# A change to a kernel

A Trainium2 kernel in raw Bass. Each change is traced through the code before it is run; then its result is given, and at the end why.

## The inputs

From the reference program:

~~~python
kernel_name = 'mk_adaln_d2_jaxref_r4_48ee40'
~~~

The reference program's inputs, by name, type and shape:

~~~text
L0_attn_x: float32 [4, 1024, 256]
L0_attn_w_qkv: float32 [768, 256]
L0_attn_w_conv1: float32 [256]
L0_ffn_Wr: float32 [48, 256]
L0_ffn_W1: float32 [48, 4, 256, 256]
L0_ffn_b1: float32 [48, 4, 256]
L0_ffn_W2: float32 [48, 4, 256, 64]
L0_ffn_b2: float32 [48, 4, 64]
L0_c: float32 [4, 256]
L0_wmod: float32 [256, 1536]
L1_attn_Wq: float32 [256, 16, 64]
L1_attn_Wk: float32 [256, 16, 64]
L1_attn_Wv: float32 [256, 16, 64]
L1_attn_Wo: float32 [16, 64, 256]
L1_attn_proj: float32 [64, 64]
L1_attn_W1: float32 [256, 1024]
L1_attn_b1: float32 [1024]
L1_attn_W2: float32 [1024, 256]
L1_attn_b2: float32 [256]
L1_attn_ln1_g: float32 [256]
L1_attn_ln1_b: float32 [256]
L1_attn_ln2_g: float32 [256]
L1_attn_ln2_b: float32 [256]
L1_ffn_W1: float32 [256, 1024]
L1_ffn_b1: float32 [1024]
L1_ffn_quantum_phases: float32 [1024]
L1_ffn_quantum_weights_real: float32 [1024]
L1_ffn_quantum_weights_imag: float32 [1024]
L1_ffn_W2: float32 [1024, 256]
L1_ffn_b2: float32 [256]
L1_c: float32 [4, 256]
L1_wmod: float32 [256, 1536]
~~~

## The kernel

This version passes the check below. Parts that the changes do not touch are left out, as marked.

~~~python
from contextlib import ExitStack
import concourse.bass as bass
from concourse import mybir
ALU = mybir.AluOpType
ACT = mybir.ActivationFunctionType
AX = mybir.AxisListType
F32 = mybir.dt.float32
F32R = mybir.dt.float32r
I32 = mybir.dt.int32
U32 = mybir.dt.uint32
P = 128
B, N, D = 4, 1024, 256
T = B * N
NT = T // P
TB = N // P
KD = D // P
G = 4
GT = G * P
NG = NT // G
E, S, M = 48, 4, 256
KS = D // S
# ... lines 22 to 26 left out
CF = DFF // P
# ... lines 28 to 32 left out
SA, CA, GA, SB, CB, GB = range(6)
# ... lines 34 to 36 left out
class Steps:
    def __init__(self, eng, sem, base=0):
        self.eng, self.sem, self.base, self.n = eng, sem, base, 0
# ... lines 40 to 44 left out
    def sync(self):
        self.eng.wait_ge(self.sem, self.base + self.n)
# ... lines 47 to 51 left out
class Maker:
    def __init__(self, nc, ctx):
        self.nc, self.ctx, self.signals = nc, ctx, []
    def sb(self, name, shape, dt=F32):
        return self.ctx.enter_context(self.nc.sbuf_tensor(name, shape, dt))
    def ps(self, name, shape, dt=F32):
        return self.ctx.enter_context(self.nc.psum_tensor(name, shape, dt))
    def sem(self, name):
        handle = self.nc.alloc_semaphore(name=name)
        self.signals.append(handle)
        return handle
# ... lines 63 to 66 left out
def layer_norm_stats(v, mv_spare, st, mv, var, tiles, x_tile, eps, var_ready):
# ... lines 68 to 74 left out
    v.eng.tensor_scalar(var[:, 0:tiles], mv[:, 0:tiles, 1], eps, None, ALU.add).then_inc(var_ready, 1)
def rsqrt_rows(pool, rstd, var, minus_half, tiles, rstd_ready):
    pool.tensor_tensor(rstd[:, 0:tiles], var[:, 0:tiles], minus_half[:, 0:tiles], ALU.pow).then_inc(rstd_ready, 1)
SHIFT_A, GAIN_A, SHIFT_B, GAIN_B = range(4)
FIRST_TILES, SECOND_TILES, FRONT_UPDATES = 2 * TB, 3 * TB // 2, 2 * G
def front(nc, mk, g, a):
    with ExitStack() as ctx:
# ... lines 82 to 94 left out
        dot, moved, coef, pair = t.sb("dot", [P, NT]), t.sb("moved", [P, NT]), t.sb("coef", [P, NT]), t.sb("pair", [P, 2, NT])
# ... lines 96 to 111 left out
        c_in, w_in, small_in, wmod_in = mk.sem("c_in"), mk.sem("w_in"), mk.sem("small_in"), [mk.sem("wmod_in0"), mk.sem("wmod_in1")]
# ... lines 113 to 137 left out
        with nc.Block() as block:
            @block.sync
            def _(sp):
# ... lines 141 to 143 left out
                weight = [a[f"L{l}_wmod"].rearrange("(k p) n -> p k n", p=P) for l in range(2)]
                sp.dma_start(wmod[:, 0, :, 0:2 * D], weight[0][:, :, 0:2 * D]).then_inc(wmod_in[0], 16)
                for b in range(B):
                    sp.dma_start(g.x[:, b * TB:(b + 1) * TB, :], source[b]).then_inc(x_in[b], 16)
                sp.dma_start(wmod[:, 0, :, 2 * D:], weight[0][:, :, 2 * D:]).then_inc(wmod_rest, 16)
                sp.dma_start(wmod[:, 1], weight[1]).then_inc(wmod_in[1], 16)
# ... lines 150 to 152 left out
                for s in (GA, GB):
                    sp.dma_start(mod[:, :, s, :], g.mod_dram[0].rearrange("b (s d) -> b s d", s=6)[:, s, :].partition_broadcast(P)).then_inc(gate_in, 16)
# ... lines 155 to 163 left out
            def _(act):
                act.dma_start(wqkv[:], a["L0_attn_w_qkv"].rearrange("(j p) c -> p j c", p=P)).then_inc(w_in, 16)
                act.dma_start(wconv[:], a["L0_attn_w_conv1"].rearrange("(j p) -> p j", p=P), allow_slow_non_contiguous=True).then_inc(w_in, 16)
# ... lines 167 to 169 left out
                act.activation(c_exp[:].rearrange("p l k b -> p (l k b)"), C_T, ACT.Exp, scale=-1.0).then_inc(c_exped, 1)
                act.wait_ge(w_turned, 1)
                for i in range(2):
                    act.activation(wT[:, i], wide[:, 2 * i:2 * i + 2, :], ACT.Copy).then_inc(w_copied, 1)
                for u in range(KD * FIRST_TILES // G):
                    n, k = u // KD, u % KD
                    act.wait_ge(x_turned, u + 1)
                    act.activation(xT[:, k, n * GT:(n + 1) * GT], ring[:, u % 2, :], ACT.Copy).then_inc(xT_ready, 1)
                def rows_of(l):
                    act.wait_ge(rows_done, l + 1)
                    act.activation(rows[:, l].rearrange("b s d -> b (s d)"), ring[0:B].rearrange("b i n -> b (i n)"), ACT.Copy).then_inc(rows_copied, 1)
                rows_of(0)
                act.wait_ge(mix_done, 1)
                act.activation(mix[:], mix_ps[0:B, 0:D], ACT.Copy).then_inc(mix_copied, 1)
# ... lines 184 to 189 left out
                act.activation(pair[:, 1, :], dot[:], ACT.Exp).then_inc(score_exp, 1)
                act.wait_ge(mix2_done, 1)
                act.activation(mix[:], mix_ps[0:B, 0:D], ACT.Copy).then_inc(mix_copied, 1)
                act.wait_ge(small_in, 32)
            @block.gpsimd
            def _(pool):
                pool.memset(g.ident[:], 0.0).then_inc(zeroed, 1)
# ... lines 197 to 373 left out
            def _(pe):
# ... lines 375 to 432 left out
                pe.wait_ge(w_in, 32)
# ... lines 434 to 462 left out
                sum_of(ALL, [pair[:].rearrange("p i n -> p (i n)")]).then_inc(all_done, 1)
# ... lines 464 to 474 left out
                for k in range(KD):
                    last = pe.transpose(ATTN[:, k * B:(k + 1) * B], keys[:, k * P:(k + 1) * P], g.ident[0:B, 0:B])
# ... lines 477 to 489 left out
                pe.transpose(PEAK_T, peak[:], g.ident[:]).then_inc(peak_turned, 1)
# ... lines 491 to 496 left out
                sum_of(ALL2, [pair[:].rearrange("p i n -> p (i n)")]).then_inc(all2_done, 1)
# ... lines 498 to 508 left out
RING = 8
TOP = 8
PHASES = 3
EP = E // PHASES
LISTS = P // EP
AHEAD, STARTS, ROUND_SLOTS, COUNTS_AT = 8, (0, 0, 12), (0, 4, 8), (0, 8, 24)
HALF = P // 2
FOLD_SLOT, ELU_SLOT, WAVE_SLOT = 3, 5, 7
def expert_choice(nc, mk, g, a):
    with ExitStack() as ctx:
# ... lines 519 to 525 stand in the diff
        lists = t.sb("lists", [P, PHASES, GT])
        h_dram = nc.dram_tensor("h_dram", (T, D), F32, kind="Internal").ap()
        sums = g.expert_sums
        w_in = [mk.sem(f"w_in{q}") for q in range(RING)]
        mod = g.modb[:].rearrange("p b (s d) -> p b s d", s=6)
# ... lines 531 to 537 stand in the diff
        w_raw = [flat(FOLD_SLOT + i).rearrange("p (k n) -> p k n", k=KD) for i in range(2)]
        w_elu = [flat(ELU_SLOT).rearrange("p (k n) -> p k n", k=KD), flat(ELU_SLOT + 1).rearrange("p (c n) -> p c n", c=CF)]
        w_wave = flat(WAVE_SLOT).rearrange("p (k n) -> p k n", k=KD)
        proj_in, fold_in, elu_w_in, wave_w_in = mk.sem("proj_in"), [mk.sem("fold_in0"), mk.sem("fold_in1")], mk.sem("elu_w_in"), mk.sem("wave_w_in")
        with ExitStack() as c3:
            t = Maker(nc, c3)
            stage = t.sb("logits_rows", [E, 2, GT])
            z, hg = t.sb("z", [P, 2, G, D]), t.sb("hg", [P, 2, G, D])
            hT = t.sb("hT", [P, 2, KD, GT])
            wrT = t.sb("wrT", [P, KD, E])
            st, mv, var, rstd, shift = (t.sb("st1", [P, G, 6]), t.sb("mv1", [P, 2, G, 2]), t.sb("var1", [P, 2, G]), t.sb("rstd1", [P, 2, G]),
                                        t.sb("shift1", [P, 2, G]))
            tp, lp, back = t.ps("tp1", [P, 2, KD, GT]), t.ps("lp1", [P, 2, GT]), t.ps("back1", [P, G, D])
# ... lines 551 to 556 left out
            with nc.Block() as block:
# ... lines 558 to 582 left out
                def _(dve):
# ... lines 584 to 596 left out
                    def logits_copy(n):
# ... lines 598 to 600 left out
                        dve.tensor_copy(stage[:, n % 2, :], lp[0:E, n % 2, :]).then_inc(logits_out, 1)
# ... lines 602 to 613 left out
                def _(act):
# ... lines 615 to 622 left out
                    def modulate(n):
# ... lines 624 to 626 left out
                        for k in range(KD):
                            last = act.activation(hT[:, n % 2, k, :], tp[:, n % 2, k, :], ACT.Identity,
                                                  scale=g.modT[:, GAIN_B, k, n // 2:n // 2 + 1], bias=g.modT[:, SHIFT_B, k, n // 2:n // 2 + 1])
                        last.then_inc(hT_ready, 1)
                    def load_ahead(n):
# ... lines 632 to 637 left out
                        if n == 4:
                            act.dma_start(w_wave, a["L1_ffn_W1"].rearrange("(k p) n -> p k n", p=P)).then_inc(wave_w_in, 16)
                    def rows(n):
# ... lines 641 to 643 left out
                        act.activation(hg[:, n % 2], back[:], ACT.Copy).then_inc(h_ready, 1)
                    act.wait_ge(wrT_done, 1)
                    act.activation(wrT[:], lp[:, 0, 0:KD * E].rearrange("p (k e) -> p k e", k=KD), ACT.Copy).then_inc(wrT_copied, 1)
                    act.activation(b1T[:].rearrange("p (i r) k -> p k i r", i=2),
                                   tp[:, 1, 0, 0:2 * 2 * 2 * E].rearrange("p (k i r) -> p k i r", k=KD, i=2),
                                   ACT.Copy).then_inc(wrT_copied, 1)
# ... lines 650 to 657 left out
                def _(pe):
                    for k in range(KD):
                        pe.transpose(lp[:, 0, k * E:(k + 1) * E], g.wr[:, k * P:(k + 1) * P], g.ident[0:E, 0:E])
                        for i in range(2):
                            last = pe.transpose(tp[:, 1, 0, (2 * k + i) * 2 * E:(2 * k + i + 1) * 2 * E],
                                                g.b1_rows[:, i, k::KD], g.ident[0:2 * E, 0:2 * E])
                    last.then_inc(wrT_done, 1)
                    pe.wait_ge(wrT_copied, 2)
                    def half_logits(n, c):
                        last = pe.matmul(lp[0:E, n % 2, :], wrT[:, c, :], hT[:, n % 2, c, :], start=(c == 0), stop=(c == KD - 1))
                        if c == KD - 1:
                            last.then_inc(logits_done, 1)
                    for n in range(NG):
# ... lines 671 to 673 left out
                        for c in range(KD):
                            for j in range(G):
                                last = pe.transpose(tp[:, n % 2, c, j * P:(j + 1) * P], z[:, n % 2, j, c * P:(c + 1) * P], g.ident[:])
# ... lines 677 to 682 left out
                        for j in range(G):
                            for c in range(KD):
                                last = pe.transpose(back[:, j, c * P:(c + 1) * P], hT[:, n % 2, c, j * P:(j + 1) * P], g.ident[:])
# ... lines 686 to 690 left out
        with ExitStack() as c2:
            t = Maker(nc, c2)
            XG, LEAD = 8, 5
            slot = t.sb("slot", [P, XG, 1], U32)
# ... lines 695 to 704 stand in the diff
            picks, topT, order, kept = t.sb("picks", [P, 2, HALF]), t.sb("topT", [P, HALF]), t.sb("order", [HALF, 2, P]), t.sb("kept", [HALF, P])
            edge_row, edge, stat, pos = t.sb("edge_row", [EP, 2]), t.sb("edge", [P, 2]), t.sb("stat", [P, 3]), t.sb("pos", [P, 7])
            off, shifts, bits_u, bits = t.sb("off", [P, 1], U32), t.sb("shifts", [P, 7], U32), t.sb("bits_u", [P, 7], U32), t.sb("bits", [P, 2, 7])
            rows_i, sign_i, sign = t.sb("rows_i", [P, 1], I32), t.sb("sign_i", [P, 1], I32), t.sb("list_sign", [P, 1])
# ... lines 709 to 717 left out
            GB_, DB_, N_, REM, OFF, ROOM, TAKEN = range(7)
            xg_in = [mk.sem(f"xg_in{q}") for q in range(XG)]
            slot_set, turned, xT_ready, up_done, gelu_done, down_done, y_ready = (
# ... lines 721 to 727 stand in the diff
            fold_out = [mk.sem("fold_out0"), mk.sem("fold_out1")]
            elu_consts, wave_consts, consts_out = mk.sem("elu_consts"), mk.sem("wave_consts_done"), mk.sem("consts_out")
# ... lines 730 to 736 left out
            with nc.Block() as block:
                @block.sync
# ... lines 739 to 744 stand in the diff
                    mod_columns = g.mod_dram[1].rearrange("b (s k p) -> s k p b", s=6, k=KD)
                    for k in range(KD):
                        sp.dma_start(g.gain_col[:, k, :], mod_columns[CB, k], allow_slow_non_contiguous=True).then_inc(cols_in, 16)
                        sp.dma_start(g.shift_col[:, k, :], mod_columns[SB, k], allow_slow_non_contiguous=True).then_inc(cols_in, 16)
# ... lines 749 to 753 left out
                    sp.dma_start(mod[:, :, 0:GB, :], g.mod_dram[1].rearrange("b (s d) -> b s d", s=6)[:, 0:GB, :].partition_broadcast(P)).then_inc(mod_in, 16)
# ... lines 755 to 759 left out
                    for e in range(E - RING):
                        sp.wait_ge(y_biased, e + 1)
                        load_expert(sp, e + RING, e % RING)
                    sp.wait_ge(mod_in, 16)
                @block.gpsimd
                def _(pool):
                    def carry_wait(n):
                        pool.wait_ge(carried, n)
                        pool.tensor_tensor(g.pool_spare[:], g.minus_half[:, 0:1], g.minus_half[:, 0:1],
                                           ALU.add).then_inc(carried, 1)
                    def gather(e):
# ... lines 771 to 777 left out
                        pool.indirect_dma_start(out=xg[:, e % XG, :], out_offset=None, in_=h_dram,
                                                in_offset=bass.IndirectOffsetOnAxis(ap=slot[:, e % XG], axis=0)).then_inc(xg_in[e % XG], 16)
                    steps = iter(range(1, 3 * E))
                    def carry():
                        carry_wait(next(steps))
                    def scatter(e):
                        pool.wait_ge(y_ready, e + 1 + 2)
                        carry()
                        pool.indirect_dma_start(out=sums[e % 2], out_offset=bass.IndirectOffsetOnAxis(ap=slot[:, e % XG], axis=0),
# ... lines 787 to 803 left out
                    pool.sem_inc(carried, 1)
                    pool.sem_inc(y_free, 2)
                    for e in range(LEAD):
                        gather(e)
                    for e in range(E):
                        scatter(e)
                        if e + LEAD < E:
                            gather(e + LEAD)
                        if e:
                            pool.wait_ge(added[(e - 1) % 2], 16 * ((e + 1) // 2))
                            pool.sem_inc(y_free, 1)
                    for done in added:
                        pool.wait_ge(done, 16 * (E // 2))
                @block.scalar
                def _(act):
                    def x_copy(e):
                        act.wait_ge(turned, e + 1)
                        act.activation(xT[:, e % 2], x_ps[:, e % 2, :].rearrange("p (k n) -> p k n", k=KD), ACT.Copy).then_inc(xT_ready, 1)
                    def gelu(e):
                        act.wait_ge(up_done, e + 1)
                        for s in range(S):
                            for c in range(KD):
                                last = act.activation(act_h[:, e % 2, s * KD + c, :], h_ps[:, e % 2, s * KD + c, :], ACT.Gelu,
# ... lines 827 to 835 stand in the diff
                    act.wait_ge(fold_turned, 1)
                    act.wait_ge(blank, 1)
                    for i in range(2):
                        rows = slice(i * DH, (i + 1) * DH)
                        last = act.activation(features[rows, i * MF:(i + 1) * MF], fold_ps[rows, 0:MF], ACT.Copy, scale=DN)
                    last.then_inc(fold_copied, 1)
                    for i in range(2):
                        act.wait_ge(fold_turned, i + 2)
                        act.activation(w_turned[:].rearrange("p c d -> p (c d)"), fold_ps, ACT.Copy).then_inc(fold_copied, 1)
                        act.wait_ge(fold_done, i + 1)
                        act.activation(w_raw[i].rearrange("p k n -> p (k n)"), fold_ps, ACT.Copy).then_inc(fold_ready, 1)
                        act.wait_ge(fold_ready, i + 1)
                        act.dma_start(g.folded[i].rearrange("(k p) n -> p k n", p=P), w_raw[i]).then_inc(fold_out[i], 16)
                    act.wait_ge(elu_consts, 1)
# ... lines 850 to 855 stand in the diff
                    x_copy(0)
                    x_copy(1)
                    gelu(0)
                    x_copy(2)
# ... lines 860 to 872 stand in the diff
                    def rounds(p, first, count):
                        for n in range(first, first + count):
                            cols = slice(n * TOP, (n + 1) * TOP)
                            v(dve.max(top[:, cols], lists[:, p, :]))
                            v(dve.max_index(at[:, cols], top[:, cols], lists[:, p, :]))
                            if n < CAP // TOP - 1:
                                v(dve.match_replace(lists[:, p, :], top[:, cols], lists[:, p, :], LOWEST))
                    def listed(p):
                        dve.sem_inc(found, 1)
                        v(dve.tensor_copy(at_f[:], at[:]))
                    def turn_back(p):
                        dve.wait_ge(top_turned, p + 1)
                        v(dve.tensor_copy(topT[:].rearrange("p (q e) -> p q e", e=EP), of_pair(pick_ps[:, 1, 0:P], 1)))
                        dve.sem_inc(topT_ready, 1)
                        v(dve.tensor_copy(kept[:], pick_ps[0:HALF, 0, 0:P]))
                    def sort(rows):
                        for i in range(7):
                            of, to = (order[0:rows, (i + x) % 2, :].rearrange("e (b i j) -> e b i j", i=2, j=P >> (i + 1)) for x in range(2))
                            v.mark(dve.tensor_tensor(to[:, :, 0, :], of[:, :, 0, :], of[:, :, 1, :], ALU.max))
                            v.mark(dve.tensor_tensor(to[:, :, 1, :], of[:, :, 0, :], of[:, :, 1, :], ALU.min))
                            v.sync()
                        dve.sem_inc(sorted_lists, 1)
                    def first_level(p):
                        dve.wait_ge(lists_sent, p + 1)
                        v(dve.tensor_tensor(order[:, 0, :], pick_ps[0:HALF, 1, P:2 * P], kept[:], ALU.max))
                        v(dve.tensor_scalar(order[:, 0, :], order[:, 0, :], sign[0:HALF, :], None, ALU.mult))
                        sort(HALF)
                    def next_level(p, i, rows):
                        dve.wait_ge(pairs_sent, 2 * p + i)
                        v(dve.tensor_copy(kept[0:rows, :], pick_ps[0:rows, 0, 0:P]))
                        v(dve.scalar_tensor_tensor(order[0:rows, 0, :], pick_ps[0:rows, 0, P:2 * P], -1.0, kept[0:rows, :], ALU.mult, ALU.max))
# ... lines 904 to 913 left out
                    def counts(p):
                        dve.wait_ge(edge_sent, p + 1)
                        v.mark(dve.tensor_copy(edge[:, 0:1], pick_ps[:, 0, 0:1]))
                        v.mark(dve.tensor_scalar(edge[:, 1:2], pick_ps[:, 0, 1:2], -1.0, None, ALU.mult))
# ... lines 918 to 922 left out
                    def placed(p):
# ... lines 924 to 927 left out
                        v.mark(dve.tensor_copy(pos[:, 0:3], pick_ps[:, 0, 4:7]))
                        v.mark(dve.tensor_scalar(col(REM), pick_ps[:, 0, 8:9], -1.0, float(CAP), ALU.mult, ALU.add))
# ... lines 930 to 937 left out
                        v.mark(dve.tensor_tensor(bits_u[:], off[:].to_broadcast([P, 7]), shifts[:], ALU.logical_shift_right))
# ... lines 939 to 956 left out
                    def indices(p):
                        dve.wait_ge(gathered, p + 1)
                        v(dve.tensor_copy(index[:, p * EP:(p + 1) * EP], pick_ps[:, 1, 0:EP]))
                        dve.sem_inc(indexed, 1)
                    def weights(p):
                        dve.wait_ge(weighed, p + 1)
                        v(dve.reciprocal(inv[:], pick_ps[:, 0, 32:32 + EP]))
                        v(dve.tensor_tensor(weight[:, p * EP:(p + 1) * EP], pick_ps[:, 0, 16:16 + EP], inv[:], ALU.mult))
# ... lines 965 to 971 stand in the diff
                    v(dve.memset(stat[:, 2:3], 1.0))
                    for i in range(2):
                        v(dve.tensor_copy(picks[:, i, :].rearrange("p (q e) -> p q e", e=EP), of_pair(g.ident[:], i)))
# ... lines 975 to 998 left out
                    for e in range(E):
# ... lines 1000 to 1032 left out
                def _(pe):
                    def turn_top(p):
                        pe.wait_ge(found, p + 1)
                        pe.wait_ge(picked, 1)
                        pe.matmul(pick_ps[0:HALF, 0, 0:P], picks[:, 0, :], top[:], start=True, stop=True)
                        pe.transpose(pick_ps[:, 1, 0:P], top[:], g.ident[:]).then_inc(top_turned, 1)
                    def send_lists(p):
                        pe.wait_ge(topT_ready, p + 1)
                        pe.matmul(pick_ps[0:HALF, 1, P:2 * P], topT[:], g.flip[:], start=True, stop=True).then_inc(lists_sent, 1)
                    def send_pairs(p, i, rows):
                        pe.wait_ge(sorted_lists, 2 * p + i)
                        for x in range(2):
                            last = pe.matmul(pick_ps[0:rows // 2, 0, x * P:(x + 1) * P], picks[0:rows, x, 0:rows // 2], order[0:rows, 1, :],
                                             start=True, stop=True)
                        last.then_inc(pairs_sent, 1)
                    def send_edge(p):
                        pe.wait_ge(edged, p + 1)
                        pe.matmul(pick_ps[:, 0, 0:2], same[0:EP, :], edge_row[:], start=True, stop=True).then_inc(edge_sent, 1)
                    def rank(p):
# ... lines 1052 to 1054 left out
                        pe.matmul(pick_ps[:, 0, 4:7], before[:], stat[:], start=True, stop=True)
                        pe.matmul(pick_ps[:, 0, 8:9], same[:], stat[:, 0:1], start=True, stop=True).then_inc(ranked, 1)
                    def join_indices(p):
                        pe.wait_ge(shifted, p + 1)
                        pe.matmul(pick_ps[:, 1, 0:EP], moved[:, 1, :], by_expert[:], start=True, stop=True).then_inc(gathered, 1)
                    def join_weights(p):
                        pe.wait_ge(valued, p + 1)
                        pe.matmul(pick_ps[:, 0, 16:16 + EP], moved_w[:, 1, :], by_expert[:], start=True, stop=True)
                        pe.matmul(pick_ps[:, 0, 32:32 + EP], g.ones[:], by_total[:], start=True, stop=True).then_inc(weighed, 1)
                    def turn(e):
                        pe.wait_ge(xg_in[e % XG], 16 * (e // XG + 1))
                        for k in range(KD):
# ... lines 1067 to 1073 stand in the diff
                                for k in range(KD):
                                    last = pe.matmul(h_ps[:, e % 2, s * KD + c, :], w1[:, e % RING, s, k, c::KD], xT[:, e % 2, k, :],
                                                     start=(k == 0), stop=(k == KD - 1))
                        last.then_inc(up_done, 1)
                    def down(e):
# ... lines 1079 to 1090 stand in the diff
                    folded_w = fold_ps.rearrange("p (k n) -> p k n", k=KD)
                    for i in range(2):
                        pe.wait_ge(fold_in[i], 16)
# ... lines 1094 to 1096 left out
                        for c in range(CH):
                            for k in range(KD):
                                last = pe.transpose(turned_w[:, c, k * P:(k + 1) * P], w_raw[i][:, k, c * P:(c + 1) * P], g.ident[:])
# ... lines 1100 to 1109 left out
                    for c in range(CF):
                        for k in range(KD):
                            pe.matmul(fold_ps[:, c:c + 1], w_elu[0][:, k, c * P:(c + 1) * P], g.ln1_col[:, 1, k:k + 1],
                                      start=(k == 0), stop=(k == KD - 1))
                    pe.wait_ge(w2_summed, CF - 1)
                    pe.matmul(fold_ps[:, 512:512 + D], g.ones[:], w2_part[:], start=True, stop=True).then_inc(elu_consts, 1)
# ... lines 1116 to 1123 stand in the diff
                    send_pairs(0, 1, HALF)
                    send_pairs(0, 2, 2 * EP)
                    send_edge(0)
# ... lines 1127 to 1130 left out
                    pe.wait_ge(consts_out, 1)
                    up(0)
                    turn(1)
                    for e in range(E):
                        if e + 1 < E:
# ... lines 1136 to 1141 stand in the diff
                            if e == COUNTS_AT[p] - 3:
                                send_lists(p)
                            if e == COUNTS_AT[p] - 2:
                                send_pairs(p, 1, HALF)
# ... lines 1146 to 1150 left out
                                rank(p)
                            if e == COUNTS_AT[p] + 3:
                                join_indices(p)
# ... lines 1154 to 1159 stand in the diff
TURN_STEP = G - 2
def split_products(pe, out, x, w, cols, start, stop):
    pe.matmul(out, x[0], w[0][:, cols], start=start, stop=False)
    pe.matmul(out, x[0], w[1][:, cols], start=False, stop=False)
    return pe.matmul(out, x[1], w[0][:, cols], start=False, stop=stop)
def project_tile(pe, out, hT, w, j):
    for half in range(2):
        cols = slice(half * 512, (half + 1) * 512)
        for k in range(KD):
            x = [part[:, k, j * P:(j + 1) * P] for part in hT]
            last = split_products(pe, out[:, cols], x, [part[:, k, :] for part in w], cols, k == 0, k == KD - 1)
# ... lines 1171 to 1182 left out
def performer_keys(nc, mk, g, a, f):
    use, order = key_ring_order()
    with ExitStack() as ctx:
# ... lines 1186 to 1194 left out
        acc, ring = t.ps("k_acc", [P, KD, HD]), t.ps("k_ring", [P, 2, HD])
# ... lines 1196 to 1199 left out
        w_in, w_high, w_low = mk.sem("kw_in"), mk.sem("kw_high"), mk.sem("kw_low")
# ... lines 1201 to 1204 left out
        peak_part, carried, peak_all, neg_ready, exp_done = (mk.sem("k_peak_part"), mk.sem("k_carried"), mk.sem("k_peak_all"),
# ... lines 1206 to 1211 left out
        with nc.Block() as block:
            @block.sync
            def _(sp):
# ... lines 1215 to 1225 left out
                sp.dma_start(raw[0], a["L1_attn_Wk"].rearrange("(k p) h d -> p k (h d)", p=P)).then_inc(w_in, 16)
                sp.dma_start(raw[1], f.folded[0].rearrange("(k p) n -> p k n", p=P)).then_inc(w_in, 16)
# ... lines 1228 to 1243 left out
            def _(pool):
# ... lines 1245 to 1247 left out
                def peak_of(n):
                    pool.wait_ge(peak_part, n + 1)
                    pool.tensor_tensor(g.pool_spare[:], tile_peak[:], tile_peak[:], ALU.add).then_inc(carried, 1)
                    pool.partition_all_reduce(g.pool_max[:], tile_peak[:], P, bass.bass_isa.ReduceOp.max).then_inc(peak_all, 1)
# ... lines 1252 to 1269 left out
            def _(dve):
# ... lines 1271 to 1284 left out
                def rows(n):
# ... lines 1286 to 1292 left out
                    dve.tensor_tensor(h, h, mod[:, b:b + 1, SA, :].to_broadcast([P, G, D]), ALU.add).then_inc(h_ready, 1)
# ... lines 1294 to 1304 left out
                def shift(i):
                    n, j = i // G, i % G
                    ps = slot(use["dash", i])
# ... lines 1308 to 1310 left out
                    dve.tensor_tensor(dash[:, n % 2, j, :].rearrange("p (h m) -> p h m", h=H), ps.rearrange("p (h m) -> p h m", h=H),
                                      half_diag[:, j, :].unsqueeze(2).to_broadcast([P, H, MF]), ALU.subtract).then_inc(shifted, 1)
# ... lines 1313 to 1389 left out
            def _(act):
# ... lines 1391 to 1399 left out
                def square(i):
# ... lines 1401 to 1403 left out
                    act.activation(squares[:, i % 2, :], slot(use["key", i]), ACT.Square, scale=0.5 ** 0.5 * DN).then_inc(squared, 1)
# ... lines 1405 to 1412 left out
                act.wait_ge(w_in, 32)
                for i in range(2):
                    act.activation(w[i][0][:], raw[i], ACT.Copy).then_inc(w_high, 1)
# ... lines 1416 to 1427 left out
                for i in range(2):
                    act.wait_ge(w_low, 2)
                    act.activation(w[i][0][:], next_raw[i], ACT.Copy).then_inc(w_high, 1)
            @block.tensor
            def _(pe):
# ... lines 1433 to 1454 left out
                def sums(n, j, k):
# ... lines 1456 to 1459 left out
                    for half in range(2):
                        cols = slice(half * 512, (half + 1) * 512)
# ... lines 1462 to 1465 left out
                def total(n):
# ... lines 1467 to 1469 left out
                    for half in range(2):
                        cols = slice(half * 512, (half + 1) * 512)
# ... lines 1472 to 1509 left out
def performer_queries(nc, mk, g, a, f):
    use, order = query_ring_order()
    with ExitStack() as ctx:
# ... lines 1513 to 1540 left out
        with nc.Block() as block:
            @block.sync
            def _(sp):
# ... lines 1544 to 1549 left out
                for b in range(B):
                    sp.dma_start(mod[:, b, SA, :], a["L1_attn_ln2_b"].partition_broadcast(P)).then_inc(ln2_b_in, 16)
                for n in (1, 0, 2):
                    load(n)
                sp.dma_start(mod[:, :, GB, :], g.mod_dram[1].rearrange("b (s d) -> b s d", s=6)[:, GB, :].partition_broadcast(P)).then_inc(gate_in, 16)
# ... lines 1555 to 1571 left out
            def _(dve):
# ... lines 1573 to 1586 left out
                def shift(i):
                    ps = by_head(slot(use["dash", i]))
# ... lines 1589 to 1635 left out
            def _(act):
                def turned_high(n):
                    act.wait_ge(turned, n)
                    act.activation(hT[0][:, n % 2], slot(use["turn", n]).rearrange("p (k n) -> p k n", k=KD), ACT.Copy).then_inc(turn_high, 1)
                def square(i):
# ... lines 1641 to 1643 left out
                    act.activation(squares, slot(use["query", i]), ACT.Square, scale=0.5 ** 0.5 * DN).then_inc(squared, 1)
# ... lines 1645 to 1647 left out
                def cross(i):
# ... lines 1649 to 1651 left out
                    act.activation(qnT[:, i % 2], turn_ps[:], ACT.Copy).then_inc(crossed_out, 1)
                def spread(b):
# ... lines 1654 to 1656 left out
                    act.activation(kv[DH:P, :, MF:P], shaped[DH:P, :, MF:P], ACT.Copy).then_inc(kv_ready, 1)
                def combined(b):
                    for half in range(2):
                        act.wait_ge(kv_out_done, 2 * b + half + 1)
                        act.activation(kv_out(b)[:, half * CH // 2:(half + 1) * CH // 2, :],
                                       slot(use["out", 2 * b + half]).rearrange("p (c d) -> p c d", c=CH // 2), ACT.Copy).then_inc(kv_out_ready, 1)
# ... lines 1663 to 1787 left out
def networks(nc, mk, g, a, y_dram, out):
# ... lines 1789 to 1791 left out
    use = ring_order()
# ... lines 1793 to 1796 left out
    with ExitStack() as ctx:
# ... lines 1798 to 1800 left out
        back, base = mod[:, :, SB, :], (mod[:, :, CB, :], mod[:, :, GA, :])
# ... lines 1802 to 1808 left out
        w2 = [(t.sb(f"ff_w2_hi{i}", [P, CF, D], F32R), t.sb(f"ff_w2_lo{i}", [P, CF, D], F32R)) for i in range(2)]
# ... lines 1810 to 1822 left out
        bank = lambda n, p: down[:, (PAIRS * n + p) % BANKS]
# ... lines 1824 to 1830 left out
        vec_in, b2_in = mk.sem("ff_vec_in"), mk.sem("ff_b2_in")
# ... lines 1832 to 1843 left out
        with nc.Block() as block:
            @block.sync
            def _(sp):
# ... lines 1847 to 1855 left out
                for i, name in enumerate(("ln1_g", "ln1_b", "b2", "ln2_g")):
                    sp.dma_start(vec[:, i, :], a[f"L1_attn_{name}"].partition_broadcast(P)).then_inc(vec_in, 16)
                sp.dma_start(b2[:, 0, :], a["L1_ffn_b2"].partition_broadcast(P)).then_inc(b2_in, 16)
# ... lines 1859 to 1872 left out
            def _(act):
                def weights_high(i):
                    act.wait_ge(raw_in, 16 * (i + 1))
                    act.activation(w1[i][0][:], raw[:], ACT.Copy).then_inc(high_done, 1)
                def weights2_high(i):
                    act.wait_ge(raw2_in, 16 * (i + 1))
                    act.activation(w2[i][0][:], raw2[:], ACT.Copy).then_inc(high2_done, 1)
                def high_part(m):
# ... lines 1881 to 1883 left out
                    act.activation(hid_hi[:, m % PARTS, :], hid[:, m % WHOLES, :], ACT.Copy).then_inc(part_high, 1)
# ... lines 1885 to 1892 left out
                def turned_high(n):
                    for i in range(KD):
                        scale = ln1_col[:, 0, i:i + 1] if is_elu(n) else gain_col[:, i, batch(n):batch(n) + 1]
                        act.wait_ge(full, turn_use(n, i) + 1)
                        act.activation(rowsT[0][:, n % 2, i, :], slot(turn_use(n, i)), ACT.Copy, scale=scale).then_inc(turn_high, 1)
# ... lines 1898 to 1922 left out
                for n in range(ITEMS):
                    if n == NG:
                        act.wait_ge(angles, 1)
                        act.activation(wav[:, SINE, :], part[:, 0, :], ACT.Sin, scale=FULL)
                        act.activation(wav[:, COSINE, :], part[:, 1, :], ACT.Sin, scale=FULL).then_inc(sines, 1)
# ... lines 1928 to 1954 left out
            def _(pool):
# ... lines 1956 to 1967 left out
                def shift_x(n):
# ... lines 1969 to 1971 left out
                    pool.tensor_tensor(x, x, b2_gate[:, batch(n):batch(n) + 1, :].to_broadcast([P, G, D]), ALU.add).then_inc(x_shifted, 1)
                def add_to_x(n, p):
# ... lines 1974 to 1976 left out
                    pool.tensor_tensor(x, x, back[:, 2 * p:2 * p + 2, :], ALU.add).then_inc(x_ready, 1)
                row_power(0)
                row_power(1)
                for n in range(ITEMS):
                    for c in range(CF):
                        low_part(n * CF + c)
                        if n == 0 and c == 5:
                            pool.wait_ge(b2_in, 16)
                            pool.tensor_tensor(b2_gate, gate, b2[:].to_broadcast([P, B, D]), ALU.mult).then_inc(b2_gated, 1)
# ... lines 1986 to 1998 left out
            def _(dve):
# ... lines 2000 to 2012 left out
                def turned_low(n):
                    for i in range(KD):
                        scale = ln1_col[:, 0, i:i + 1] if is_elu(n) else gain_col[:, i, batch(n):batch(n) + 1]
# ... lines 2016 to 2021 left out
                def weights2_low(i):
                    dve.wait_ge(high2_done, i + 1)
                    dve.tensor_tensor(w2[i][1][:], raw2[:], w2[i][0][:].bitcast(F32), ALU.subtract).then_inc(low2_done, 1)
# ... lines 2025 to 2186 left out
            def _(pe):
# ... lines 2188 to 2198 left out
                def up(n, c):
# ... lines 2200 to 2204 left out
                    for d in range(KD):
                        cols = slice(c * P, (c + 1) * P)
# ... lines 2207 to 2243 left out
        mk = Maker(nc, ctx)
# ... lines 2245 to 2247 left out
        g.ident, g.flip, g.ones = mk.sb("ident", [P, P]), mk.sb("flip", [P, P]), mk.sb("ones", [P, P])
# ... lines 2249 to 2251 left out
        g.gain_col, g.shift_col = mk.sb("ff_gain_col", [P, KD, B]), mk.sb("ff_shift_col", [P, KD, B])
# ... lines 2253 to 2285 left out
~~~

## The check

Each version is built for the chip and then run in the instruction-level simulator with its race detector on. The run must end, and the outputs must be finite and agree with the reference within bounds. A version can fail by a data race, a semaphore race, a deadlock, NaN or inf, wrong values, a read of memory that it has not written, or a refusal by the build. The simulator fills memory that was never written with NaN and refuses most reads of bytes that still belong to an earlier tile.

## Change 1, to the kernel above

~~~diff
--- before.py
+++ after.py
@@ -519,7 +519,7 @@
         t = Maker(nc, ctx)
         w1 = t.sb("w1", [P, RING, S, KD, M])
         w2 = t.sb("w2", [P, RING, S, KD, KS])
-        b2_rows = t.sb("b2_rows", [P, RING, D])
+        b2_rows, b2T = t.sb("b2_rows", [E, D]), t.sb("b2T", [P, KD, E])
         b1T = t.sb("b1T", [P, E * S, KD])
         index = t.sb("index", [P, E], U32)
         weight = t.sb("weight", [P, E])
@@ -531,7 +531,6 @@
         def load_expert(eng, e, q):
             eng.dma_start(w1[:, q], a["L0_ffn_W1"][bass.ds(e, 1)].rearrange("a s (p k) m -> p (a s) k m", k=KD)).then_inc(w_in[q], 16)
             eng.dma_start(w2[:, q], a["L0_ffn_W2"][bass.ds(e, 1)].rearrange("a s (p k) n -> p (a s) k n", k=KD)).then_inc(w_in[q], 16)
-            eng.dma_start(b2_rows[:, q, :], a["L0_ffn_b2"][bass.ds(e, 1)].rearrange("a s n -> (a s n)").partition_broadcast(P)).then_inc(w_in[q], 16)
         lists_in = [mk.sem("lists_in0"), mk.sem("lists_in1")]
         proj2 = t.sb("proj2", [MF, 2, DH])
         flat = lambda q: w1[:, q].rearrange("p s k m -> p (s k m)")
@@ -695,10 +694,11 @@
             xg = t.sb("xg", [P, XG, D])
             xT = t.sb("xT", [P, 2, KD, P])
             act_h = t.sb("act_h", [P, 2, S * KD, P])
-            y, biased_y = t.sb("y", [P, 2, D]), t.sb("biased_y", [P, 2, D])
+            y, yT = t.sb("y", [P, 2, D]), t.sb("yT", [P, 2, KD, P])
             x_ps = t.ps("x_ps", [P, 2, D])
             h_ps = t.ps("h_ps", [P, 2, S * KD, P])
-            y_ps = t.ps("y_ps", [P, 2, D])
+            both_ps = t.ps("y_ps", [P, 2, D])
+            yT_ps, y_ps = both_ps[:, 0].rearrange("p (k n) -> p k n", k=KD), both_ps[:, 1]
             pick_ps = t.ps("pick_ps", [P, 2, 512])
             fold_ps = h_ps[:].rearrange("p q c n -> p (q c n)")
             top, at, at_f = t.sb("top", [P, CAP]), t.sb("at", [P, CAP], U32), t.sb("at_f", [P, CAP])
@@ -721,7 +721,8 @@
                 mk.sem("slot_set"), mk.sem("xg_turned"), mk.sem("xT_ready"), mk.sem("up_done"),
                 mk.sem("gelu_done"), mk.sem("down_done"), mk.sem("y_ready"))
             added = [mk.sem("added_even"), mk.sem("added_odd")]
-            carried, y_free, y_biased = mk.sem("pool_carried"), mk.sem("y_free"), mk.sem("y_biased")
+            carried, y_free, y_biased, y_back = mk.sem("pool_carried"), mk.sem("y_free"), mk.sem("y_biased"), mk.sem("y_back")
+            b2_in = mk.sem("b2_in")
             mod_in, cols_in, w2_summed = mk.sem("mod1_in"), mk.sem("cols_in"), mk.sem("w2_summed")
             fold_turned, fold_copied, fold_done, fold_ready, blank = (
                 mk.sem("fold_turned"), mk.sem("fold_copied"), mk.sem("fold_done"), mk.sem("fold_ready"), mk.sem("features_blank"))
@@ -739,6 +740,7 @@
                 def _(sp):
                     for e in range(FOLD_SLOT):
                         load_expert(sp, e, e)
+                    sp.dma_start(b2_rows[:], a["L0_ffn_b2"].rearrange("e s n -> e (s n)")).then_inc(b2_in, 16)
                     sp.dma_start(g.b1_elu[:], columns(a["L1_attn_b1"]), allow_slow_non_contiguous=True).then_inc(cols_in, 16)
                     for i, name in enumerate(("ln1_g", "ln1_b")):
                         sp.dma_start(g.ln1_col[:, i, :], columns(a[f"L1_attn_{name}"]), allow_slow_non_contiguous=True).then_inc(cols_in, 16)
@@ -827,9 +829,9 @@
                                                       bias=b1T[:, e * S + s, c:c + 1])
                         last.then_inc(gelu_done, 1)
                     def weigh(e):
-                        act.wait_ge(y_biased, e + 1)
+                        act.wait_ge(y_back, e + 1)
                         act.wait_ge(y_free, e + 1)
-                        act.activation(y[:, e % 2, :], biased_y[:, e % 2, :], ACT.Copy, scale=weight[:, e:e + 1]).then_inc(y_ready, 1)
+                        act.activation(y[:, e % 2, :], y_ps, ACT.Copy, scale=weight[:, e:e + 1]).then_inc(y_ready, 1)
                     def exps(p):
                         act.wait_ge(edge_ready, p + 1)
                         act.activation(ex[:], top[:], ACT.Exp, bias=edge[:, 1:2]).then_inc(top_exp, 1)
@@ -850,6 +852,7 @@
                     act.activation(g.elu_const[:], fold_ps[:, 0:CF], ACT.Copy)
                     act.activation(g.w2_sum[:], fold_ps[:, 512:512 + D], ACT.Copy)
                     act.wait_ge(wave_consts, 1)
+                    act.activation(b2T[:], fold_ps[:, 1536:1536 + KD * E].rearrange("p (k e) -> p k e", k=KD), ACT.Copy)
                     act.activation(g.wave_const[:].rearrange("p c b -> p (c b)"), fold_ps[:, 1024:1024 + CF * B], ACT.Copy).then_inc(consts_out, 1)
                     exps(0)
                     act.sem_inc(y_ready, 2)
@@ -860,13 +863,15 @@
                     for e in range(E):
                         if e + 1 < E:
                             gelu(e + 1)
-                        weigh(e)
+                        if e:
+                            weigh(e - 1)
                         if e + 3 < E:
                             x_copy(e + 3)
                         if e == COUNTS_AT[1]:
                             exps(1)
                         if e == COUNTS_AT[2]:
                             exps(2)
+                    weigh(E - 1)
                 @block.vector
                 def _(dve):
                     v = Steps(dve, own)
@@ -965,7 +970,9 @@
                     def add(e):
                         dve.wait_ge(down_done, e + 1)
                         dve.wait_ge(y_ready, e + 1)
-                        dve.tensor_tensor(biased_y[:, e % 2, :], y_ps[:, e % 2, :], b2_rows[:, e % RING, :], ALU.add).then_inc(y_biased, 1)
+                        if e == 0:
+                            dve.wait_ge(consts_out, 1)
+                        dve.tensor_tensor(yT[:, e % 2], yT_ps, b2T[:, :, e:e + 1].to_broadcast([P, KD, P]), ALU.add).then_inc(y_biased, 1)
                     v(dve.tensor_reduce(by_expert[:], g.ident[:].rearrange("p (n e) -> p e n", e=EP), AX.X, ALU.add))
                     v(dve.tensor_copy(same[:].rearrange("p (n e) -> p n e", e=EP), by_expert[:].unsqueeze(1).to_broadcast([P, LISTS, EP])))
                     dve.sem_inc(same_ready, 1)
@@ -1067,7 +1074,7 @@
                             last = pe.transpose(x_ps[:, e % 2, k * P:(k + 1) * P], xg[:, e % XG, k::KD], g.ident[:])
                         last.then_inc(turned, 1)
                     def up(e):
-                        pe.wait_ge(w_in[e % RING], 48 * (e // RING + 1))
+                        pe.wait_ge(w_in[e % RING], 32 * (e // RING + 1))
                         pe.wait_ge(xT_ready, e + 1)
                         for s in range(S):
                             for c in range(KD):
@@ -1079,12 +1086,19 @@
                         pe.wait_ge(gelu_done, e + 1)
                         if e:
                             pe.wait_ge(y_biased, e)
-                        for s in range(S):
-                            cols = slice(s * KS, (s + 1) * KS)
+                        for pair in range(S // 2):
                             for c in range(KD):
-                                last = pe.matmul(y_ps[:, e % 2, cols], act_h[:, e % 2, s * KD + c, :], w2[:, e % RING, s, c, :],
-                                                 start=(c == 0), stop=(c == KD - 1))
+                                for i in range(2):
+                                    s = 2 * pair + i
+                                    last = pe.matmul(yT_ps[i * KS:(i + 1) * KS, pair, :], w2[:, e % RING, s, c, :], act_h[:, e % 2, s * KD + c, :],
+                                                     start=(c == 0), stop=(c == KD - 1))
                         last.then_inc(down_done, 1)
+                    def back(e):
+                        pe.wait_ge(y_biased, e + 1)
+                        pe.wait_ge(y_ready, e + 2)
+                        for k in range(KD):
+                            last = pe.transpose(y_ps[:, k * P:(k + 1) * P], yT[:, e % 2, k, :], g.ident[:])
+                        last.then_inc(y_back, 1)
                     pe.wait_ge(proj_in, 32)
                     pe.transpose(fold_ps[:, 0:MF], proj2[:].rearrange("m i d -> m (i d)"), g.ident[0:MF, 0:MF]).then_inc(fold_turned, 1)
                     turned_w = fold_ps.rearrange("p (c d) -> p c d", c=CH)
@@ -1116,8 +1130,11 @@
                     pe.wait_ge(wave_w_in, 16)
                     for c in range(CF):
                         for k in range(KD):
-                            last = pe.matmul(fold_ps[:, 1024 + c * B:1024 + (c + 1) * B], w_wave[:, k, c * P:(c + 1) * P], g.shift_col[:, k, :],
-                                             start=(k == 0), stop=(k == KD - 1))
+                            pe.matmul(fold_ps[:, 1024 + c * B:1024 + (c + 1) * B], w_wave[:, k, c * P:(c + 1) * P], g.shift_col[:, k, :],
+                                      start=(k == 0), stop=(k == KD - 1))
+                    pe.wait_ge(b2_in, 16)
+                    for k in range(KD):
+                        last = pe.transpose(fold_ps[:, 1536 + k * E:1536 + (k + 1) * E], b2_rows[:, k * P:(k + 1) * P], g.ident[0:E, 0:E])
                     last.then_inc(wave_consts, 1)
                     turn_top(0)
                     send_lists(0)
@@ -1136,6 +1153,8 @@
                             up(e + 1)
                         if e + 2 < E:
                             turn(e + 2)
+                        if e:
+                            back(e - 1)
                         for p in range(1, PHASES):
                             if e == COUNTS_AT[p] - 4:
                                 turn_top(p)
@@ -1154,6 +1173,7 @@
                             if e == COUNTS_AT[p] + 5:
                                 join_weights(p)
                         down(e)
+                    back(E - 1)
         mk.clear_signals()
 KV_RING = 3
 Q_AHEAD = 2
~~~

### Trace

1. The diff, in its order.
 - `b2_rows` changes from [P, RING, D] to [E, D] = [48, 256], and `b2T` [128, 2, 48] is new.
 - `load_expert` loses its third DMA, so each load adds 32 to `w_in[q]` instead of 48.
 - `biased_y` goes and `yT` [P, 2, KD, P] comes. The "y_ps" tensor becomes `both_ps`, viewed as `yT_ps` (first half) and `y_ps` (second half).
 - Semaphores `y_back` and `b2_in` are new. SP loads `b2_rows` once.
 - `weigh(e)` waits on `y_back` and reads PSUM `y_ps`.
 - ACT copies `b2T` from `fold_ps[:, 1536:1632]`. Its loop calls `weigh(e - 1)`, with `weigh(E - 1)` at the end.
 - DVE `add` writes `yT` from `yT_ps` plus `b2T`, after `consts_out` for e = 0.
 - `up` waits for multiples of 32. `down` makes transposed output with w2 as the stationary operand. `back(e)` is new.
 - PE transposes b2 before `wave_consts`, and calls `back(e - 1)` before `down(e)`.

2. Space. `b2_rows` was 8 × 256 × 4 = 8192 bytes per partition. It is now 1024, plus 384 for `b2T`. `yT` is 2048 bytes, as `biased_y` was. SBUF use shrinks. PSUM in this scope is x_ps 2 KiB, h_ps 2·8·128·4 = 8 KiB, both_ps 2 KiB, pick_ps 4 KiB: 16 KiB, all eight banks. Every size is a whole number of banks, so `both_ps` fills exactly one bank, and both `yT_ps` and `y_ps` lie in it.

3. Weight semaphores. Does 32 match? Two DMAs of 16 per load, and `up(e)` waits 32·(e//8 + 1): e = 0 gives 32, e = 8 gives 64, e = 47 gives 192 after six loads. The refill of slot e % 8 waits on `y_biased >= e + 1`, which follows `down_done` and so the last w2 read. The counts agree.

4. The b2 route. SP's DMA fills `b2_rows`, and PE waits `b2_in >= 16` before transposing [48, 128] into [128, 48] at columns 1536 + 48k. Those columns end at 1632, inside the fourth h_ps bank. `last.then_inc(wave_consts, 1)` now sits on the later transpose, and PE completes matmuls in order, so the wave columns are covered too. ACT copies `b2T` before the instruction that raises `consts_out`, and the ACT queue is FIFO. DVE waits for that at e = 0, and PE waits for it before `up(0)` reuses h_ps. The new reads have a writer under the right name.

5. Values. In `down`, s = 2·pair + i puts output column n of split s at partition 64·i + n of `yT_ps[:, pair]`. That is feature 128·pair + 64·i + n, which is b2 transposed block k = pair. The operands are [128, 64] stationary and [128, 128] moving; the output is [64, 128] starting at partition 0 or 64, which are legal column tiles. The arithmetic still gives weight·(y + b2).

6. Accumulation bits. Groups i = 0 and i = 1 are open together: starts at c = 0 for both, then c = 1 for both. Does the second start clear the first group's bits? The Trainium skill's PSUM page limits the clearing to the bank and the quadrants written. Group 0 is quadrants 0–1 and group 1 is quadrants 2–3, so they do not meet. Pair 1 starts only after pair 0 has finished; clearing bits leaves its data alone.

7. Could the new order deadlock? `y_ready` starts at 2 by `act.sem_inc(y_ready, 2)`, and `weigh(e)` makes it e + 3. `back(0)` waits for 2: met. `back(1)` waits for 3, after `weigh(0)`, which ACT reaches in its trip 1 once `back(0)` has run in PE's trip 1. `back(47)` waits for 49, which is `weigh(46)`; ACT runs that in trip 47 before the final `weigh(47)`. `up(e + 1)` needs `x_copy(e + 1)`, which ACT did in trip e − 2 after `weigh(e - 3)`. There is no cycle in the printed lines.

8. SBUF reuse of `yT`. `add(e)` overwrites slot e % 2, last read by `back(e - 2)`. It waits `down_done >= e + 1`, and `down(e)` follows `back(e - 1)` on PE, where matmuls complete in order. That closes it.

9. The shared bank of `both_ps`. Three engines touch it: PE writes in `down` and `back`, DVE reads in `add`, ACT reads in `weigh`. Is each cross-engine pair ordered?
 - `back(e)` against `add(e)`: `pe.wait_ge(y_biased, e + 1)` orders them.
 - `back(e)` against `weigh(e - 1)`: `pe.wait_ge(y_ready, e + 2)` orders them.
 - `down(e)` against `add(e - 1)`: `pe.wait_ge(y_biased, e)` orders them.
 - `down(e)` against `weigh(e - 1)` remains.

10. Trip e = 1. PE runs `back(0)` and raises `y_back` to 1. It then runs `down(1)`, which waits only `gelu_done >= 2` and `y_biased >= 1`. `gelu(1)` was issued in ACT's trip 0, before any `weigh`; `add(0)` was already required by `back(0)`. ACT in trip 1 runs `gelu(2)` and then `weigh(0)`, released by `y_back >= 1`, which reads `both_ps[:, 1]` on all 128 partitions. Nothing makes `down(1)` wait for `y_ready >= 3`, and nothing makes `weigh(0)` wait for `down(1)`. A TensorE write and a ScalarE read of one bank and all four quadrants are therefore unordered.

11. Middle trip e = 20: `back(19)` waits `y_ready >= 21`, which is `weigh(18)`. `down(20)` then runs with `weigh(19)` still free to run. Last, `down(47)` against `weigh(46)` is the same; only `back(47)` is free of it, since no `down` follows. The bytes differ (first half against second), but the skill's PSUM page puts collisions at bank × quadrant whatever the columns, with no hardware stall.

12. Does `add` add a second pair? `add(1)` waits `down_done >= 2` and `y_ready >= 2`, already met by the initial 2. `weigh(0)` raises it to 3, so the DVE read of `yT_ps` is also unordered with the ACT read of `y_ps` in the same bank. The old code had no ACT reader there, since `weigh` read `biased_y` in SBUF.

13. Timing: `gelu(2)` may delay `weigh(0)` past `down(1)` on some schedules, but then `add(1)` runs near it. Only delays, not waits, would keep the engines apart.

14. Weighing. Counts, shapes, bits and values close. The finding is the single bank behind `yT_ps` and `y_ps`: ACT's `weigh(e - 1)` has no order against PE's `down(e)` or DVE's `add(e)`, first at e = 1 and then on every trip. The forecast is a PSUM bank conflict, reported as a data race. The remaining doubt is whether the detector reports disjoint columns of one bank.

Verdict before the run: it fails with a data race (chance of passing: 13 in 100).

### Result

The version failed with a data race.

~~~text
PsumBankConflict: PSUM bank conflict (core 0): Activation READ(y_ps) and the earlier PE WRITE(y_ps) both use PSUM bank 5, partitions 0-31, and nothing orders them: the earlier instruction is PE instruction #542 and engine Activation is only synchronized with PE instructions through #535.
Prior Instruction I-4254 :  PE Matmult out=[dt.float32@y_ps_set+128:[[512, 64], [1, 128]]] in=[dt.float32@act_h_set+1664:[[2048, 128], [1, 128]], dt.float32@w2_set+832:[[4096, 128], [1, 64]]] start_tensor_calc=False stop_tensor_calc=True tile_size=(128, 64) tile_position=(0, 0) 
Current Instruction I-2401 : ACT Activation wait:S[y_free]>=1 out=[dt.float32@y_set:[[512, 128], [1, 256]]] in=[dt.float32@y_ps_set+256:[[512, 128], [1, 256]], 0, dt.float32@weight_set:[[48, 128], [1, 1]], 0] func=ActivationFunctionType.Copy  update:S[y_ready]++1
~~~

## Trying a fix

Step 10 found it: the ACT read waits `y_free` >= 1, so it is `weigh(0)`; the prior PE write's offsets, `act_h` 1664 and `w2` 832, give e = 1, s = 2, c = 1, in `down(1)`. `down(e)` needs a wait for `weigh(e - 1)`, `y_ready` >= e + 2; bank 5 has no spare neighbour.

~~~diff
--- before.py
+++ after.py
@@ -1087,4 +1087,5 @@
                         if e:
                             pe.wait_ge(y_biased, e)
+                            pe.wait_ge(y_ready, e + 2)
                         for pair in range(S // 2):
                             for c in range(KD):
~~~

`y_ready` starts at 2 and `weigh(e - 1)` makes it e + 2, so `down(e)` follows that read, and `add(e)` follows it through `down_done`. The new risk is a deadlock: `weigh(e - 1)` needs `back(e - 1)`, `up(e + 1)` and `turn(e + 2)`, all before `down(e)` on PE. `exps(1)` and `exps(2)` rest on left-out DVE lines, which likely run early enough. Tensor sizes stay unchanged. Chance of passing: 88 in 100.

The patched version passed the check.

The run confirms that the added wait removes the reported conflict and that nothing deadlocks, which the forecast had left to a guess at left-out DVE lines. The patched version was not run on a chip. The wait cures the fault and keeps the whole change. It gives up the overlap of `down(e)` with `weigh(e - 1)`. Two separate banks would keep that overlap, but step 2 counts all eight as allocated.

## Why change 1 failed

The rule that decides the case comes from the message and from the Trainium skill's PSUM page: two engines must be ordered per bank × quadrant, disjoint columns included. Before the change `weigh` read `biased_y` in SBUF, so ACT did not read that bank. A chip could therefore raise a collision and return wrong reads (not run).

The trace in hindsight. The verdict's forecast of a data race was right, by the real cause. Steps 10 and 11 decided it, and both hold. The doubt in step 14 is settled: the checker does report disjoint columns of one bank. Step 12's second pair, `add(1)` against `weigh(0)`, stands in the code but was not reported. In the patched version the same wait closes it, since `add(e)` waits for `down_done` and `down(e)` now follows `weigh(e - 1)`. Step 13's timing remark is a guess that the verdict did not need.

To carry over. When a change gives one PSUM tensor a second role that another engine reads or writes, work out which banks its views occupy. Then check that every two accesses by different engines to one bank and quadrant are ordered, by a wait or by a chain of waits, even when their columns are disjoint.
